# A change to a kernel

A Trainium2 kernel in Tile for eight cores. Each change is traced through the code before it is run; then its result is given, and at the end why.

## The inputs

From the reference program:

~~~python
kernel_name = 'mk_perceiver_d1_seqx_r4_9ce5fa'
~~~

The reference program's inputs, by name, type and shape, before any split over the cores:

~~~text
x: bfloat16 [2, 256, 256]
ctx_1024: bfloat16 [2, 4096, 256]
L0_xattn_Wq: bfloat16 [256, 1024]
L0_xattn_bq: bfloat16 [1024]
L0_xattn_Wk: bfloat16 [256, 1024]
L0_xattn_bk: bfloat16 [1024]
L0_xattn_Wv: bfloat16 [256, 1024]
L0_xattn_bv: bfloat16 [1024]
L0_xattn_Wo: bfloat16 [1024, 256]
L0_xattn_bo: bfloat16 [256]
L0_attn_W_q: bfloat16 [256, 256]
L0_attn_W_k: bfloat16 [256, 256]
L0_attn_W_v: bfloat16 [256, 256]
L0_attn_W_o: bfloat16 [256, 256]
L0_attn_W_down_kv: bfloat16 [256, 64]
L0_attn_W_up_k: bfloat16 [64, 256]
L0_attn_W_up_v: bfloat16 [64, 256]
L0_ffn_w_gate: bfloat16 [704, 256]
L0_ffn_w_up: bfloat16 [704, 256]
L0_ffn_w_down: bfloat16 [256, 704]
~~~

## The kernel

This version passes the check below.

~~~python
import numpy as np
import concourse.bass as bass
from concourse import mybir
BF = mybir.dt.bfloat16
F32 = mybir.dt.float32
I32 = mybir.dt.int32
ACTF = mybir.ActivationFunctionType
ALU = mybir.AluOpType
AX = mybir.AxisListType
PE = mybir.EngineType.PE
ALL8 = [list(range(8))]
B = ("core_a",)
def input_shard_spec():
    four = ("core_b", "hbm")
    eight = ("core_a", "core_b", "hbm")
    return {
        "x": ("core_a", None, None),
        "ctx_1024": ("core_a", None, None),
        "L0_xattn_Wq": (None, four),
        "L0_xattn_Wk": (None, four),
        "L0_xattn_Wv": (None, four),
        "L0_xattn_bq": (four,),
        "L0_xattn_bk": (four,),
        "L0_xattn_bv": (four,),
        "L0_ffn_w_gate": (eight, None),
        "L0_ffn_w_up": (eight, None),
        "L0_ffn_w_down": (eight, None),
    }
def kernel(tc, ins, outs):
    nc = tc.nc
    x = ins["x"][0]
    ctx = ins["ctx_1024"][0]
    out = outs[0]
    pid_sp = nc.sync.partition_id()
    own_sp = (pid_sp & 3) * 64
    pid_v = nc.vector.partition_id()
    own_v = nc.s_assert_within((pid_v & 3) * 64, 0, 192)
    grp_v = nc.s_assert_within(pid_v & 4, 0, 4)
    pid_t = nc.tensor.partition_id()
    own_t = nc.s_assert_within((pid_t & 3) * 64, 0, 192)
    grp_t = nc.s_assert_within(pid_t & 4, 0, 4)
    t = np.arange(256, dtype=np.float32)
    dec = np.exp(-0.01 * np.abs(t[:, None] - t[None, :])).astype(np.float32) / 16.0
    dec = dec.reshape(2, 128, 4, 64).transpose(2, 1, 0, 3)
    dec_d = nc.inline_tensor(np.ascontiguousarray(dec.reshape(4 * 128, 128)), name="decay_tab")
    hm = (np.arange(128)[:, None] // 16 % 2 == np.arange(2)[None, :]).astype(np.float32)
    hm_d = nc.inline_tensor(np.ascontiguousarray(hm), name="headmask_tab")
    with (
        tc.sbuf_pool(name="sb", bufs=1) as sb,
        tc.sbuf_pool(name="wk", bufs=3) as wk,
        tc.psum_pool(name="psc", bufs=2) as psc,
        tc.psum_pool(name="ppj", bufs=2) as ppj,
        tc.psum_pool(name="pav", bufs=2) as pav,
    ):
        def T(shape, dt, name):
            return sb.tile(shape, dt, name=name)
        warm = T([128, 512], BF, "warm")
        nc.vector.memset(warm[:], 0.0)
        ones = T([1, 128], BF, "ones")
        nc.vector.memset(ones[:], 1.0)
        eps = T([128, 1], F32, "eps")
        nc.vector.memset(eps[:], 1e-5)
        ident = T([128, 128], BF, "ident")
        nc.gpsimd.memset(ident[:], 1.0)
        nc.gpsimd.affine_select(out=ident[:], in_=ident[:], pattern=[[-1, 128]], compare_op=ALU.is_equal, fill=0.0, base=0, channel_multiplier=1)
        vext = T([128, 2, 32, 130], BF, "vext")
        for e in range(2):
            nc.gpsimd.memset(vext[:, :, :, 65 * e + 64 : 65 * e + 65], 1.0)
        v2 = T([128, 2, 16, 17], BF, "v2")
        nc.gpsimd.memset(v2[:, :, :, 16:17], 1.0)
        def load_kp(name, src, eng):
            tl = T([128, 2, 256], BF, name)
            eng.dma_start(out=tl[:], in_=src.rearrange("(k p) n -> p k n", p=128))
            return tl
        nc.scalar.preload_act_table_set("natural_log_exp_and_others")
        x_sb = load_kp("x_sb", x, nc.sync)
        w_k = load_kp("w_k", ins["L0_xattn_Wk"], nc.scalar)
        w_v = load_kp("w_v", ins["L0_xattn_Wv"], nc.scalar)
        wq = load_kp("wq", ins["L0_xattn_Wq"], nc.scalar)
        cxT = [T([128, 2, 512], BF, f"cxT{i}") for i in range(8)]
        for i in range(8):
            nc.sync.dma_start_transpose(cxT[i][:], ctx[512 * i : 512 * i + 512, :])
        bq = T([128, 2], BF, "bq")
        bv = T([128, 2], BF, "bv")
        with nc.allow_non_contiguous_dma(reason="small"):
            nc.gpsimd.dma_start(out=bq[:], in_=ins["L0_xattn_bq"].rearrange("(k p) -> p k", p=128))
            nc.gpsimd.dma_start(out=bv[:], in_=ins["L0_xattn_bv"].rearrange("(k p) -> p k", p=128))
        wf = T([88, 3, 256], BF, "wf")
        nc.gpsimd.dma_start(out=wf[:, 0, :], in_=ins["L0_ffn_w_gate"][:, :])
        nc.gpsimd.dma_start(out=wf[:, 1, :], in_=ins["L0_ffn_w_up"][:, :])
        nc.gpsimd.dma_start(out=wf[:, 2, :], in_=ins["L0_ffn_w_down"][:, :].flatten().rearrange("(p f) -> p f", p=88))
        ak = load_kp("ak", ins["L0_attn_W_k"], nc.sync)
        av_ = load_kp("av_", ins["L0_attn_W_v"], nc.sync)
        adn = T([128, 2, 64], BF, "adn")
        nc.sync.dma_start(out=adn[:], in_=ins["L0_attn_W_down_kv"].rearrange("(k p) n -> p k n", p=128))
        auk = T([64, 256], BF, "auk")
        nc.sync.dma_start(out=auk[:], in_=ins["L0_attn_W_up_k"][:, :])
        auv = T([64, 256], BF, "auv")
        nc.sync.dma_start(out=auv[:], in_=ins["L0_attn_W_up_v"][:, :])
        wo = T([128, 8, 256], BF, "wo")
        nc.sync.dma_start(out=wo[:], in_=ins["L0_xattn_Wo"].rearrange("(k p) n -> p k n", p=128))
        bo = T([1, 256], BF, "bo")
        nc.sync.dma_start(out=bo[:], in_=ins["L0_xattn_bo"][:].unsqueeze(0))
        x_own = T([64, 256], BF, "x_own")
        nc.sync.dma_start(out=x_own[:], in_=x[bass.ds(own_sp, 64), :])
        dect = T([128, 2, 64], F32, "dect")
        nc.sync.dma_start(out=dect[:], in_=dec_d[bass.ds(own_sp * 2, 128), :].rearrange("p (t q) -> p t q", t=2))
        hmask = T([128, 2], F32, "hmask")
        nc.sync.dma_start(out=hmask[:], in_=hm_d[:, :])
        aq = load_kp("aq", ins["L0_attn_W_q"], nc.sync)
        ao = load_kp("ao", ins["L0_attn_W_o"], nc.sync)
        def stats2(src, name):
            st = wk.tile([128, 2, 6], F32, name=name + "_st")
            mv = wk.tile([128, 2, 2], F32, name=name + "_mv")
            rs = wk.tile([128, 2], F32, name=name + "_rs")
            for i in range(2):
                nc.vector.bn_stats(out=st[:, i], in_=src(i))
                nc.vector.bn_aggr(out=mv[:, i], in_=st[:, i])
            nc.scalar.activation(rs[:], mv[:, :, 1], ACTF.Ln, bias=eps[:])
            nc.scalar.activation(rs[:], rs[:], ACTF.Exp, scale=-0.5)
            return mv, rs
        def layernorm(dst, src, n, name):
            st = wk.tile([128, 6], F32, name=name + "_st")
            mv = wk.tile([128, 2], F32, name=name + "_mv")
            rs = wk.tile([128, 1], F32, name=name + "_rs")
            nc.vector.bn_stats(out=st[:n], in_=src)
            nc.vector.bn_aggr(out=mv[:n], in_=st[:n])
            nc.scalar.activation(rs[:n], mv[:n, 1:2], ACTF.Ln, bias=eps[:n])
            nc.scalar.activation(rs[:n], rs[:n], ACTF.Exp, scale=-0.5)
            nc.vector.tensor_scalar(dst, src, mv[:n, 0:1], rs[:n, 0:1], ALU.subtract, ALU.mult)
        kT = [T([128, 32, 128], BF, f"kT{p}") for p in range(2)]
        def evac(eng, dst, src):
            if eng is nc.scalar:
                eng.copy(dst, src)
            else:
                eng.tensor_copy(dst, src)
        R = [slice(0, 64), slice(64, 128)]
        def kproj(p, i, eng=None):
            pt = ppj.tile([128, 512], F32, name="ps_k", tag="pj")
            for k in range(2):
                nc.tensor.matmul(pt[:], w_k[:, k, 128 * p : 128 * p + 128], cxT[i][:, k, :], start=(k == 0), stop=(k == 1))
            evac(eng or nc.vector, kT[p][:, 4 * i : 4 * i + 4, :].rearrange("p t k -> p (t k)"), pt[:])
        def vproj(p, i, eng=None):
            pt = ppj.tile([128, 4, 128], F32, name="ps_v", tag="pj")
            for t in range(4):
                for k in range(2):
                    nc.tensor.matmul(pt[:, t, :], cxT[i][:, k, 128 * t : 128 * t + 128], w_v[:, k, 128 * p : 128 * p + 128], start=(k == 0), stop=(k == 1))
            dst = vext[:, p, 4 * i : 4 * i + 4, :].rearrange("p s (h d) -> p s h d", h=2)[:, :, :, 0:64]
            evac(eng or nc.vector, dst, pt[:].rearrange("p t (h d) -> p t h d", h=2))
        pex = {}
        def scores(p, s):
            pt = psc.tile([128, 2, 2, 256], F32, name="ps_s", tag="sc")
            for k in range(2):
                for e in range(2):
                    nc.tensor.matmul(pt[:, e, k, :], kT[p][R[e], 2 * s + k, :], qT[R[e], p, :], start=True, stop=True)
            ex = wk.tile([128, 2, 2, 256], BF, name="ex", tag="ex", bufs=4)
            nc.scalar.activation(ex[:], pt[:], ACTF.Exp)
            pex[(p, s)] = ex
        acc = {}
        def avmm(p, s):
            if s == 0:
                acc[p] = pav.tile([128, 2, 2, 65], F32, name="acc", tag="acc")
            ex = pex.pop((p, s))
            for k in range(2):
                for e in range(2):
                    for qt in range(2):
                        nc.tensor.matmul(acc[p][:, qt, e, :], ex[:, e, k, 128 * qt : 128 * qt + 128], vext[:, p, 2 * s + k, 65 * e : 65 * e + 65],
                                         start=(s == 0 and k == 0 and e == 0 and qt == 0), stop=(s == 15 and k == 1), skip_group_check=True)
        oTm = [T([128, 256], BF, f"oTm{p}") for p in range(2)]
        onorm = {}
        def normalize(p):
            rec = wk.tile([128, 2, 2, 1], F32, name="orec")
            on = wk.tile([128, 2, 2, 64], BF, name="on")
            a = acc[p]
            nc.vector.reciprocal(rec[:], a[:, :, :, 64:65])
            nc.vector.tensor_tensor(on[:], a[:, :, :, 0:64], rec[:].broadcast_to([128, 2, 2, 64]), ALU.mult)
            onorm[p] = on
        def transpose_o(p):
            on = onorm[p]
            po = (psc if p else ppj).tile([128, 2, 128], BF, name="ps_o", tag="sc" if p else "pj")
            for qt in range(2):
                nc.tensor.transpose(po[:, qt, :], on[:, qt].rearrange("p e d -> p (e d)"), ident[:])
            nc.vector.tensor_scalar(oTm[p][:], po[:].rearrange("p t q -> p (t q)"), bvf[:, p : p + 1], None, ALU.add)
        oTe = [T([128, 8, 256], BF, f"oTe{p}") for p in range(2)]
        def exchange(p):
            with tc.collective(replica_groups=ALL8, shared_outs=[oTe[p][:]], sems=1) as cc:
                (recv,) = cc.sems
                inc = cc.remote_dma_broadcast_einops(oTe[p][:], oTm[p][:], remote_sem=recv, repeat="R p f -> S p R f")
                cc.wait_inc(recv, inc, acquire=[oTe[p][:]])
        p1 = None
        pX = None
        def own_rows(lhsT, rhs, first):
            nc.tensor.matmul(pX[0:64, :], lhsT, rhs, start=first, stop=False, skip_group_check=True)
            for h in range(2):
                nc.tensor.matmul(pX[64:128, 128 * h : 128 * h + 128], lhsT, rhs[:, 128 - 128 * h : 256 - 128 * h], start=first and h == 0, stop=False, skip_group_check=True)
        def x1_begin():
            for i in range(2):
                nc.tensor.matmul(p1[i][:], ident[:], x_sb[:, i, :], start=True, stop=False, skip_group_check=True)
                nc.tensor.matmul(p1[i][:], ones[:, :], bo[:], start=False, stop=False, skip_group_check=True)
        def x1_pair(p):
            for i in range(2):
                for c in range(4):
                    nc.tensor.matmul(p1[i][:], oTe[p][:, bass.ds(grp_t + c, 1), 128 * i : 128 * i + 128].rearrange("p a q -> p (a q)"), wo[:, 2 * c + p, :],
                                     start=False, stop=(p == 1 and c == 3), skip_group_check=True)
        def own_begin():
            own_rows(ident[:64, :64], x_own[:], True)
            own_rows(ones[:, :64], bo[:], False)
        oT_own = [T([128, 4, 64], BF, f"oT_own{p}") for p in range(2)]
        def own_slice(p):
            nc.vector.tensor_copy(oT_own[p][:], oTe[p][:, bass.ds(grp_v, 4), bass.ds(own_v, 64)])
        def own_pair(p):
            for c in range(4):
                own_rows(oT_own[p][:, c, :], wo[:, 2 * c + p, :], False)
        def fp4(dst, src, n, nb, w, eng2, name):
            am = w.tile([128, nb], F32, name=name + "_am")
            sc = w.tile([128, nb], F32, name=name + "_sc")
            iv = w.tile([128, nb], F32, name=name + "_iv")
            xq = w.tile([128, nb, 16], F32, name=name + "_x")
            m = w.tile([128, nb, 16], F32, name=name + "_m")
            nc.vector.tensor_reduce(out=am[:n], in_=src, axis=AX.X, op=ALU.max, apply_absolute_value=True)
            yield
            nc.vector.tensor_scalar(sc[:n], am[:n], 1.0 / 6.0, 1e-12, ALU.mult, ALU.max)
            nc.vector.reciprocal(iv[:n], sc[:n])
            nc.vector.tensor_scalar(iv[:n], iv[:n], 1.0 - 2.0**-22, None, ALU.mult)
            eng2.tensor_tensor(xq[:n], src, iv[:n].unsqueeze(2).broadcast_to([n, nb, 16]), ALU.mult)
            yield
            yield
            yield
            nc.vector.tensor_scalar(m[:n].bitcast(I32), xq[:n].bitcast(I32), 0x7F800000, None, ALU.bitwise_and)
            yield
            nc.vector.tensor_scalar(m[:n], m[:n], 1.0, 1.5 * 2.0**22, ALU.max, ALU.mult)
            eng2.tensor_tensor(xq[:n], xq[:n], m[:n], ALU.add)
            eng2.tensor_tensor(xq[:n], xq[:n], m[:n], ALU.subtract)
            eng2.tensor_tensor(dst, xq[:n], sc[:n].unsqueeze(2).broadcast_to([n, nb, 16]), ALU.mult)
            yield
        wfq = T([88, 3, 256], BF, "wfq")
        dn_d = nc.dram_tensor("dn_scratch", [88, 256], BF, kind="Internal")
        wdq = T([32, 704], BF, "wdq")
        wTm = T([128, 544], BF, "wTm")
        nc.gpsimd.memset(wTm[:], 0.0)
        wTe = T([128, 8, 544], BF, "wTe")
        CH = [(0, 128), (128, 128), (352, 128), (480, 128), (256, 96), (608, 96)]
        def quant_weights():
            yield from fp4(wfq[:].rearrange("p a (b s) -> p (a b) s", s=16), wf[:].rearrange("p a (b s) -> p (a b) s", s=16), 88, 48, sb, nc.gpsimd, "wq4")
            nc.sync.dma_start(out=dn_d[:, :], in_=wfq[:, 2, :])
            nc.sync.dma_start(out=wdq[:], in_=dn_d[:, :].flatten().rearrange("(p f) -> p f", p=32))
        def ffn_weights():
            pt = ppj.tile([128, 544], BF, name="ps_w", tag="pj")
            for a in range(2):
                for k in range(2):
                    c0 = (2 * a + k) * 88
                    nc.tensor.transpose(pt[:, c0 : c0 + 88], wfq[:, a, 128 * k : 128 * k + 128], ident[:88, :88])
            for n, (i0, sz) in enumerate(CH):
                nc.tensor.transpose(pt[:sz, 352 + 32 * n : 384 + 32 * n], wdq[:, i0 : i0 + sz], ident[:32, :32])
            nc.vector.tensor_copy(wTm[:, 0:480], pt[:, 0:480])
            nc.vector.tensor_copy(wTm[0:96, 480:544], pt[0:96, 480:544])
            with tc.collective(replica_groups=ALL8, shared_outs=[wTe[:]], sems=1) as cc:
                (recv,) = cc.sems
                inc = cc.remote_dma_broadcast_einops(wTe[:], wTm[:], remote_sem=recv, repeat="R p f -> S p R f")
                cc.wait_inc(recv, inc, acquire=[wTe[:]])
        kk = T([128, 2, 256], BF, "kk")
        vv = T([128, 2, 256], BF, "vv")
        sT = T([128, 2, 256], BF, "sT")
        aT = T([64, 256], BF, "aT")
        lw = [None]
        def latent1_mm():
            lw[0] = psc.tile([128, 2, 512], F32, name="ps_l", tag="sc")
            pt = lw[0][:, 0].rearrange("p (j n) -> p j n", j=2)
            for j in range(2):
                for i in range(2):
                    nc.tensor.matmul(pt[:, j, 128 * i : 128 * i + 128], ak[:, i, 128 * j : 128 * j + 128], ident[:], start=True, stop=False, skip_group_check=True)
                    nc.tensor.matmul(pt[:, j, 128 * i : 128 * i + 128], av_[:, i, 128 * j : 128 * j + 128], ident[:], start=False, stop=True, skip_group_check=True)
        def latent1_ev():
            nc.scalar.copy(sT[:].rearrange("p j n -> p (j n)"), lw[0][:, 0])
        def latent2():
            pt2 = lw[0][0:64, 1, 0:256]
            for j in range(2):
                nc.tensor.matmul(pt2, adn[:, j, :], sT[:, j, :], start=(j == 0), stop=(j == 1))
            nc.scalar.copy(aT[:], pt2)
        def latent3():
            pt3 = psc.tile([128, 2, 512], F32, name="ps_l3", tag="sc")
            for n, (dst, up) in enumerate(((kk, auk), (vv, auv))):
                for i in range(2):
                    nc.tensor.matmul(pt3[:, n, 256 * i : 256 * i + 256], aT[:, 128 * i : 128 * i + 128], up[:], start=True, stop=True)
                evac(nc.scalar if n else nc.vector, dst[:].rearrange("p j n -> p (j n)"), pt3[:, n])
        def keep_warm(n):
            wp = psc.tile([128, 512], F32, name="ps_warm", tag="sc")
            for _ in range(n):
                nc.tensor.matmul(wp[:], warm[:, 0:128], warm[:], start=True, stop=True)
        xn = T([128, 2, 256], BF, "xn")
        xnT = T([128, 2, 256], BF, "xnT")
        bq8 = T([128, 2], F32, "bq8")
        bvf = T([128, 2], F32, "bvf")
        qT = T([128, 2, 256], BF, "qT")
        units = [(f, p, i) for p in range(2) for i in range(8) for f in (kproj, vproj)]
        def unit(n, eng=None):
            if n < 32:
                f, p, i = units[n]
                f(p, i, eng)
        with tc.manual_schedule(engines={PE, mybir.EngineType.Pool, mybir.EngineType.DVE, mybir.EngineType.Activation}):
            wps = psc.tile([128, 512], F32, name="ps_warm", tag="sc")
            for _ in range(8):
                nc.tensor.matmul(wps[:], warm[:, 0:128], warm[:], start=True, stop=True)
            mv, rs = stats2(lambda i: x_sb[:, i, :], "ln1")
            for i in range(2):
                nc.vector.tensor_scalar(xn[:, i, :], x_sb[:, i, :], mv[:, i, 0:1], rs[:, i : i + 1], ALU.subtract, ALU.mult)
            unit(0, nc.scalar)
            unit(1, nc.scalar)
            ps = psc.tile([128, 2, 256], BF, name="ps_xt", tag="sc")
            for i in range(2):
                for k in range(2):
                    nc.tensor.transpose(ps[:, k, 128 * i : 128 * i + 128], xn[:, i, 128 * k : 128 * k + 128], ident[:])
            nc.vector.tensor_copy(xnT[:], ps[:])
            nc.vector.tensor_scalar(bq8[:], bq[:], 0.125, None, ALU.mult)
            unit(2, nc.scalar)
            psq = psc.tile([128, 2, 256], F32, name="ps_q", tag="sc")
            for p in range(2):
                for k in range(2):
                    nc.tensor.matmul(psq[:, p, :], wq[:, k, 128 * p : 128 * p + 128], xnT[:, k, :], start=(k == 0), stop=(k == 1))
            nc.scalar.activation(qT[:, 0, :], psq[:, 0, :], ACTF.Identity, bias=bq8[:, 0:1], scale=0.125)
            nc.vector.tensor_scalar(qT[:, 1, :], psq[:, 1, :], 0.125, bq8[:, 1:2], ALU.mult, ALU.add)
            unit(3)
            unit(4)
            nc.vector.tensor_copy(bvf[:], bv[:])
            bg = quant_weights()
            for b in range(16):
                for n in (2 * b, 2 * b + 1):
                    scores(*divmod(n, 16))
                for n in (2 * b - 2, 2 * b - 1):
                    if n >= 0:
                        avmm(*divmod(n, 16))
                if b == 8:
                    normalize(0)
                unit(2 * b + 5)
                unit(2 * b + 6)
                if b == 9:
                    transpose_o(0)
                    exchange(0)
                if b >= 1:
                    next(bg, None)
                    next(bg, None)
                if b == 11:
                    ffn_weights()
                if b == 13:
                    own_slice(0)
                if b == 14:
                    p1 = [ppj.tile([128, 256], F32, name=f"ps_x1{i}", tag="pj") for i in range(2)]
                    x1_begin()
                if b == 15:
                    x1_pair(0)
            avmm(1, 14)
            avmm(1, 15)
            normalize(1)
            latent1_mm()
            latent1_ev()
            pX = pav.tile([128, 256], F32, name="ps_own", tag="acc")
            own_begin()
            transpose_o(1)
            exchange(1)
            latent2()
            own_pair(0)
            latent3()
            own_slice(1)
            x1_pair(1)
            mv, rs = stats2(lambda i: p1[i][:], "ln2")
            own_pair(1)
            xn1 = T([128, 2, 256], BF, "xn1")
            xn1T = T([128, 2, 256], BF, "xn1T")
            nmr = wk.tile([128, 1], F32, name="nmr")
            nc.vector.tensor_scalar(nmr[:], mv[:, 1, 0:1], rs[:, 1:2], -1.0, ALU.mult, ALU.mult)
            nc.vector.tensor_scalar(xn1[:, 0, :], p1[0][:], mv[:, 0, 0:1], rs[:, 0:1], ALU.subtract, ALU.mult)
            nc.scalar.activation(xn1[:, 1, :], p1[1][:], ACTF.Identity, bias=nmr[:], scale=rs[:, 1:2])
            pst = psc.tile([128, 2, 1024], BF, name="ps_xt1", tag="sc")
            for i in range(2):
                for k in range(2):
                    nc.tensor.transpose(pst[:, k, 128 * i : 128 * i + 128], xn1[:, i, 128 * k : 128 * k + 128], ident[:])
            nc.vector.tensor_copy(xn1T[:, 0], pst[:, 0, 0:256])
            nc.scalar.copy(xn1T[:, 1], pst[:, 1, 0:256])
            pq = pav.tile([128, 2, 64], F32, name="ps_q2", tag="acc")
            for m in range(2):
                for k in range(2):
                    nc.tensor.matmul(pq[:, m, :], aq[:, k, 128 * m : 128 * m + 128], xn1T[:, k, bass.ds(own_t, 64)], start=(k == 0), stop=(k == 1))
            qb = T([128, 2, 2, 64], BF, "qb")
            nc.vector.tensor_tensor(qb[:], pq[:].unsqueeze(2).broadcast_to([128, 2, 2, 64]), hmask[:].unsqueeze(1).unsqueeze(3).broadcast_to([128, 2, 2, 64]), ALU.mult)
            krT = T([128, 2, 256], BF, "krT")
            pk = [ppj.tile([128, 256], F32, name=f"ps_kr{m}", tag="pj") for m in range(2)]
            for m in range(2):
                for k in range(2):
                    nc.tensor.matmul(pk[m][:], kk[:, k, 128 * m : 128 * m + 128], xn1T[:, k, :], start=(k == 0), stop=(k == 1))
            nc.scalar.copy(krT[:, 0], pk[0][:])
            nc.vector.tensor_copy(krT[:, 1], pk[1][:])
            pv = ppj.tile([128, 2, 256], F32, name="ps_vr", tag="pj")
            for kt in range(2):
                for k in range(2):
                    nc.tensor.matmul(pv[:, kt, :], xn1T[:, k, 128 * kt : 128 * kt + 128], vv[:, k, :], start=(k == 0), stop=(k == 1))
            nc.scalar.copy(v2[:, :, :, 0:16], pv[:].rearrange("p t (h d) -> p t h d", h=16))
            ss = [psc.tile([128, 2, 2, 256], F32, name="ps_sa", tag="sc"), psc.tile([128, 2, 2, 256], F32, name="ps_sb", tag="sc")]
            for kt in range(2):
                for m in range(2):
                    for r in range(4):
                        rr = slice(32 * r, 32 * r + 32)
                        nc.tensor.matmul(ss[r // 2][:, r % 2, kt, 128 * m : 128 * m + 128], krT[rr, m, 128 * kt : 128 * kt + 128], qb[rr, m].rearrange("p a q -> p (a q)"), start=True, stop=True)
            e2 = T([128, 2, 2, 2, 2, 2, 64], BF, "e2")
            po2 = ppj.tile([128, 8, 17], F32, name="ps_o2", tag="pj")
            for g in range(2):
                for kt in range(2):
                    sd = wk.tile([128, 2, 4, 64], F32, name="sd", tag="sd", bufs=4)
                    nc.vector.tensor_tensor(sd[:], ss[g][:, :, kt, :].rearrange("p r (a q) -> p r a q", a=4), dect[:, kt, :].unsqueeze(1).unsqueeze(1).broadcast_to([128, 2, 4, 64]), ALU.mult)
                    nc.scalar.activation(e2[:, g, kt].rearrange("p r m a q -> p r (m a) q"), sd[:], ACTF.Exp)
                    for j in range(4):
                        for m in range(2):
                            pr = 4 * g + j
                            nc.tensor.matmul(po2[64 * m : 64 * m + 64, pr, :], e2[:, g, kt, j // 2, m, j % 2, :], v2[:, kt, 8 * m + pr, :],
                                             start=(g == 0 and kt == 0 and j == 0), stop=(kt == 1), skip_group_check=True)
            flag = T([1, 1], I32, "flag")
            nc.vector.memset(flag[:], 0)
            o2n = T([128, 8, 16], BF, "o2n")
            rc2 = T([128, 8, 1], F32, "rc2")
            nc.vector.reciprocal(rc2[:], po2[:, :, 16:17])
            nc.vector.tensor_tensor(o2n[:], po2[:, :, 0:16], rc2[:].broadcast_to([128, 8, 16]), ALU.mult)
            pt2 = ppj.tile([128, 128], BF, name="ps_t2", tag="pj")
            nc.tensor.transpose(pt2[:], o2n[:].rearrange("p a d -> p (a d)"), ident[:])
            o2T = T([128, 128], BF, "o2T")
            nc.vector.tensor_copy(o2T[:], pt2[:])
            for m in range(2):
                own_rows(o2T[:, 64 * m : 64 * m + 64], ao[:, m, :], False)
            DL = 2.0**-21
            KR = 1.5 * 2.0**22
            def round_fp4(dst, y, rs_, bsc, nb, name):
                iv = wk.tile([128, nb], F32, name=name + "_iv")
                sc = wk.tile([128, nb], F32, name=name + "_sc")
                n = wk.tile([128, nb, 16], F32, name=name + "_n")
                c = wk.tile([128, nb, 16], F32, name=name + "_c")
                bc = [128, nb, 16]
                nc.vector.reciprocal(iv[:], bsc)
                if rs_ is None:
                    nc.vector.tensor_tensor(n[:], y, iv[:].unsqueeze(2).broadcast_to(bc), ALU.mult)
                else:
                    nc.vector.scalar_tensor_tensor(n[:], y, rs_, iv[:].unsqueeze(2).broadcast_to(bc), ALU.mult, ALU.mult)
                nc.vector.tensor_scalar(sc[:], bsc, 1.0 - DL, None, ALU.mult)
                nc.vector.tensor_scalar(c[:].bitcast(I32), n[:].bitcast(I32), 0x7F800000, None, ALU.bitwise_and)
                nc.vector.tensor_scalar(c[:], c[:], 1.0, KR, ALU.max, ALU.mult)
                nc.vector.tensor_tensor(n[:], n[:], c[:], ALU.add)
                nc.vector.tensor_tensor(n[:], n[:], c[:], ALU.subtract)
                nc.vector.tensor_tensor(dst, n[:], sc[:].unsqueeze(2).broadcast_to(bc), ALU.mult)
            st3 = wk.tile([128, 6], F32, name="st3")
            mv3 = wk.tile([128, 2], F32, name="mv3")
            rs3 = wk.tile([128, 1], F32, name="rs3")
            rc3 = wk.tile([128, 1], F32, name="rc3")
            y3 = wk.tile([128, 8, 16], F32, name="y3")
            am3 = wk.tile([128, 8], F32, name="am3")
            b3 = wk.tile([128, 8], F32, name="b3")
            nc.vector.bn_stats(out=st3[:], in_=pX[:])
            nc.vector.bn_aggr(out=mv3[:], in_=st3[:])
            nc.scalar.activation(rs3[:], mv3[:, 1:2], ACTF.Ln, bias=eps[:])
            nc.scalar.activation(rs3[:], rs3[:], ACTF.Exp, scale=-0.5)
            nc.scalar.activation(rc3[:], rs3[:], ACTF.Copy, scale=1.0 / (6.0 * (1.0 - DL)))
            nc.scalar.preload_act_table_set("silu_and_others")
            nc.vector.tensor_scalar(y3[:], pX[:, 0:128].rearrange("p (b s) -> p b s", s=16), mv3[:, 0:1], None, ALU.subtract)
            nc.vector.tensor_reduce(out=am3[:], in_=y3[:], axis=AX.X, op=ALU.max, apply_absolute_value=True)
            nc.vector.tensor_scalar(b3[:], am3[:], rc3[:, 0:1], 1e-12 / (1.0 - DL), ALU.mult, ALU.max)
            xq = T([128, 8, 16], BF, "xq")
            round_fp4(xq[:], y3[:], rs3[:, 0:1], b3[:], 8, "xq4")
            ptx = ppj.tile([128, 128], BF, name="ps_xq", tag="pj")
            nc.tensor.transpose(ptx[:], xq[:].rearrange("p b s -> p (b s)"), ident[:])
            xqT = T([128, 2, 64], BF, "xqT")
            nc.vector.tensor_copy(xqT[:].rearrange("p h r -> p (h r)"), ptx[:])
            pg = psc.tile([128, 2, 512], F32, name="ps_gu", tag="sc")
            for a in range(2):
                for k in range(2):
                    for h in range(2):
                        nc.tensor.matmul(pg[64 * h : 64 * h + 64, a, 0:352].rearrange("p (r i) -> p r i", r=4), xqT[:, k, :],
                                         wTe[:, 4 * h : 4 * h + 4, (2 * a + k) * 88 : (2 * a + k) * 88 + 88],
                                         start=(k == 0), stop=(k == 1), skip_group_check=True)
            sg = T([128, 352], F32, "sg")
            nc.scalar.activation(sg[:], pg[:, 0, 0:352], ACTF.Silu)
            hh = T([128, 22, 16], F32, "hh")
            nc.vector.tensor_tensor(hh[:].rearrange("p b s -> p (b s)"), pg[:, 1, 0:352], sg[:], ALU.mult)
            amh = wk.tile([128, 22], F32, name="amh")
            bh = wk.tile([128, 22], F32, name="bh")
            nc.vector.tensor_reduce(out=amh[:], in_=hh[:], axis=AX.X, op=ALU.max, apply_absolute_value=True)
            nc.vector.tensor_scalar(bh[:], amh[:], 1.0 / (6.0 * (1.0 - DL)), 1e-12 / (1.0 - DL), ALU.mult, ALU.max)
            hq = T([128, 22, 16], BF, "hq")
            round_fp4(hq[:], hh[:], None, bh[:], 22, "hq4")
            hqf = hq[:].rearrange("p b s -> p (b s)")
            pth = [ppj.tile([128, 2, 128], BF, name="ps_h0", tag="pj"), ppj.tile([128, 2, 128], BF, name="ps_h1", tag="pj")]
            for c in range(3):
                sz = 128 if c < 2 else 96
                nc.tensor.transpose(pth[c // 2][:sz, c % 2, :], hqf[:, 128 * c : 128 * c + sz], ident[:])
            hT = T([128, 3, 128], BF, "hT")
            nc.vector.tensor_copy(hT[:, 0:2], pth[0][:])
            nc.scalar.copy(hT[:96, 2], pth[1][:96, 0])
            order = [(0, 0, 0, 128), (1, 0, 1, 128), (2, 1, 0, 128), (3, 1, 1, 128), (4, 0, 2, 96), (5, 1, 2, 96)]
            for n, (ch, half, c, sz) in enumerate(order):
                for h in range(2):
                    nc.tensor.matmul(pX[64 * h : 64 * h + 64, 0:128].rearrange("p (r o) -> p r o", r=4), hT[:sz, c, 64 * half : 64 * half + 64],
                                     wTe[:sz, 4 * h : 4 * h + 4, 352 + 32 * ch : 352 + 32 * ch + 32], start=False, stop=(n == 5), skip_group_check=True)
            res = T([64, 256], BF, "res")
            nc.vector.tensor_copy(res[:, 0:128], pX[0:64, 0:128])
            nc.vector.tensor_copy(res[:, 128:256], pX[64:128, 0:128])
        rv = nc.values_load(flag[0:1, 0:1], min_val=0, max_val=1)
        with tc.If(rv > 0, preferred_fallthrough_block=False):
            nc.vector.memset(res[:], 1.0)
            nc.scalar.copy(res[:], x_own[:])
            pz = ppj.tile([128, 512], F32, name="pz", tag="pj")
            nc.tensor.matmul(pz[:], ident[:], warm[:], start=True, stop=True)
            nc.gpsimd.tensor_copy(res[:], x_own[:])
            nc.vector.tensor_copy(warm[:], pz[:])
        fin = T([64, 8, 256], BF, "fin")
        with tc.collective(replica_groups=ALL8, shared_outs=[fin[:]], sems=1) as cc:
            (recv,) = cc.sems
            inc = cc.remote_dma_broadcast_einops(fin[:], res[:], remote_sem=recv, repeat="R p f -> S p R f")
            cc.wait_inc(recv, inc, acquire=[fin[:]])
        nc.sync.dma_start(out=out.rearrange("b (r p) e -> p (b r) e", p=64), in_=fin[:])
~~~

## The check

Each version is built for the chip and then run in the instruction-level simulator with its race detector on. The run must end, and the outputs must be finite and agree with the reference within bounds. A version can fail by a data race, a semaphore race, a deadlock, NaN or inf, wrong values, a read of memory that it has not written, or a refusal by the build. The simulator fills memory that was never written with NaN and refuses most reads of bytes that still belong to an earlier tile. Tile gives a tile its slot at its first write; tiles of one tag take their slots in the order in which the code first writes them, while other ready work may be reordered; a deadlock over slots is found when the kernel is built.

## Change 1, to the kernel above

~~~diff
--- before.py
+++ after.py
@@ -44,6 +44,8 @@
     dec = dec.reshape(2, 128, 4, 64).transpose(2, 1, 0, 3)
     dec_d = nc.inline_tensor(np.ascontiguousarray(dec.reshape(4 * 128, 128)), name="decay_tab")
     hm = (np.arange(128)[:, None] // 16 % 2 == np.arange(2)[None, :]).astype(np.float32)
+    tt = np.arange(256, dtype=np.float32)
+    dq_d = nc.inline_tensor(np.ascontiguousarray((np.exp(-0.01 * np.abs(tt[:, None] - tt[None, :])) / 16.0).astype(np.float32)), name="decay_rows")
     hm_d = nc.inline_tensor(np.ascontiguousarray(hm), name="headmask_tab")
     with (
         tc.sbuf_pool(name="sb", bufs=1) as sb,
@@ -56,6 +58,8 @@
             return sb.tile(shape, dt, name=name)
         warm = T([128, 512], BF, "warm")
         nc.vector.memset(warm[:], 0.0)
+        onesc = T([128, 1], BF, "onesc")
+        nc.vector.memset(onesc[:], 1.0)
         ones = T([1, 128], BF, "ones")
         nc.vector.memset(ones[:], 1.0)
         eps = T([128, 1], F32, "eps")
@@ -166,8 +170,16 @@
                     for qt in range(2):
                         nc.tensor.matmul(acc[p][:, qt, e, :], ex[:, e, k, 128 * qt : 128 * qt + 128], vext[:, p, 2 * s + k, 65 * e : 65 * e + 65],
                                          start=(s == 0 and k == 0 and e == 0 and qt == 0), stop=(s == 15 and k == 1), skip_group_check=True)
-        oTm = [T([128, 256], BF, f"oTm{p}") for p in range(2)]
+        oTm = [T([128, 258], BF, f"oTm{p}") for p in range(2)]
+        for p in range(2):
+            nc.vector.memset(oTm[p][:, 256:258], 0.0)
         onorm = {}
+        def sums_ok(dst, d, n):
+            cl = wk.tile([128, n], F32, name="ok_cl")
+            eq = wk.tile([128, n], F32, name="ok_eq")
+            nc.vector.tensor_scalar(cl[:], d, 2.0**59, 2.0**60, ALU.max, ALU.min)
+            nc.vector.tensor_tensor(eq[:], cl[:], d, ALU.is_equal)
+            nc.vector.tensor_reduce(out=dst, in_=eq[:], axis=AX.X, op=ALU.min)
         def normalize(p):
             rec = wk.tile([128, 2, 2, 1], F32, name="orec")
             on = wk.tile([128, 2, 2, 64], BF, name="on")
@@ -175,13 +187,14 @@
             nc.vector.reciprocal(rec[:], a[:, :, :, 64:65])
             nc.vector.tensor_tensor(on[:], a[:, :, :, 0:64], rec[:].broadcast_to([128, 2, 2, 64]), ALU.mult)
             onorm[p] = on
+            sums_ok(oTm[p][:, 256:257], a[:, :, :, 64].rearrange("p t e -> p (t e)"), 4)
         def transpose_o(p):
             on = onorm[p]
             po = (psc if p else ppj).tile([128, 2, 128], BF, name="ps_o", tag="sc" if p else "pj")
             for qt in range(2):
                 nc.tensor.transpose(po[:, qt, :], on[:, qt].rearrange("p e d -> p (e d)"), ident[:])
-            nc.vector.tensor_scalar(oTm[p][:], po[:].rearrange("p t q -> p (t q)"), bvf[:, p : p + 1], None, ALU.add)
-        oTe = [T([128, 8, 256], BF, f"oTe{p}") for p in range(2)]
+            nc.vector.tensor_scalar(oTm[p][:, 0:256], po[:].rearrange("p t q -> p (t q)"), bvf[:, p : p + 1], None, ALU.add)
+        oTe = [T([128, 8, 258], BF, f"oTe{p}") for p in range(2)]
         def exchange(p):
             with tc.collective(replica_groups=ALL8, shared_outs=[oTe[p][:]], sems=1) as cc:
                 (recv,) = cc.sems
@@ -195,8 +208,9 @@
                 nc.tensor.matmul(pX[64:128, 128 * h : 128 * h + 128], lhsT, rhs[:, 128 - 128 * h : 256 - 128 * h], start=first and h == 0, stop=False, skip_group_check=True)
         def x1_begin():
             for i in range(2):
-                nc.tensor.matmul(p1[i][:], ident[:], x_sb[:, i, :], start=True, stop=False, skip_group_check=True)
-                nc.tensor.matmul(p1[i][:], ones[:, :], bo[:], start=False, stop=False, skip_group_check=True)
+                nc.tensor.matmul(p1[i][:], ones[:, :], bo[:], start=True, stop=False, skip_group_check=True)
+            for i in range(2):
+                nc.tensor.matmul(p1[i][:], ident[:], x_sb[:, i, :], start=False, stop=False, skip_group_check=True)
         def x1_pair(p):
             for i in range(2):
                 for c in range(4):
@@ -287,85 +301,19 @@
             wp = psc.tile([128, 512], F32, name="ps_warm", tag="sc")
             for _ in range(n):
                 nc.tensor.matmul(wp[:], warm[:, 0:128], warm[:], start=True, stop=True)
-        xn = T([128, 2, 256], BF, "xn")
-        xnT = T([128, 2, 256], BF, "xnT")
-        bq8 = T([128, 2], F32, "bq8")
-        bvf = T([128, 2], F32, "bvf")
-        qT = T([128, 2, 256], BF, "qT")
-        units = [(f, p, i) for p in range(2) for i in range(8) for f in (kproj, vproj)]
-        def unit(n, eng=None):
-            if n < 32:
-                f, p, i = units[n]
-                f(p, i, eng)
-        with tc.manual_schedule(engines={PE, mybir.EngineType.Pool, mybir.EngineType.DVE, mybir.EngineType.Activation}):
-            wps = psc.tile([128, 512], F32, name="ps_warm", tag="sc")
-            for _ in range(8):
-                nc.tensor.matmul(wps[:], warm[:, 0:128], warm[:], start=True, stop=True)
-            mv, rs = stats2(lambda i: x_sb[:, i, :], "ln1")
-            for i in range(2):
-                nc.vector.tensor_scalar(xn[:, i, :], x_sb[:, i, :], mv[:, i, 0:1], rs[:, i : i + 1], ALU.subtract, ALU.mult)
-            unit(0, nc.scalar)
-            unit(1, nc.scalar)
-            ps = psc.tile([128, 2, 256], BF, name="ps_xt", tag="sc")
-            for i in range(2):
-                for k in range(2):
-                    nc.tensor.transpose(ps[:, k, 128 * i : 128 * i + 128], xn[:, i, 128 * k : 128 * k + 128], ident[:])
-            nc.vector.tensor_copy(xnT[:], ps[:])
-            nc.vector.tensor_scalar(bq8[:], bq[:], 0.125, None, ALU.mult)
-            unit(2, nc.scalar)
-            psq = psc.tile([128, 2, 256], F32, name="ps_q", tag="sc")
-            for p in range(2):
-                for k in range(2):
-                    nc.tensor.matmul(psq[:, p, :], wq[:, k, 128 * p : 128 * p + 128], xnT[:, k, :], start=(k == 0), stop=(k == 1))
-            nc.scalar.activation(qT[:, 0, :], psq[:, 0, :], ACTF.Identity, bias=bq8[:, 0:1], scale=0.125)
-            nc.vector.tensor_scalar(qT[:, 1, :], psq[:, 1, :], 0.125, bq8[:, 1:2], ALU.mult, ALU.add)
-            unit(3)
-            unit(4)
-            nc.vector.tensor_copy(bvf[:], bv[:])
-            bg = quant_weights()
-            for b in range(16):
-                for n in (2 * b, 2 * b + 1):
-                    scores(*divmod(n, 16))
-                for n in (2 * b - 2, 2 * b - 1):
-                    if n >= 0:
-                        avmm(*divmod(n, 16))
-                if b == 8:
-                    normalize(0)
-                unit(2 * b + 5)
-                unit(2 * b + 6)
-                if b == 9:
-                    transpose_o(0)
-                    exchange(0)
-                if b >= 1:
-                    next(bg, None)
-                    next(bg, None)
-                if b == 11:
-                    ffn_weights()
-                if b == 13:
-                    own_slice(0)
-                if b == 14:
-                    p1 = [ppj.tile([128, 256], F32, name=f"ps_x1{i}", tag="pj") for i in range(2)]
-                    x1_begin()
-                if b == 15:
-                    x1_pair(0)
-            avmm(1, 14)
-            avmm(1, 15)
-            normalize(1)
-            latent1_mm()
-            latent1_ev()
-            pX = pav.tile([128, 256], F32, name="ps_own", tag="acc")
-            own_begin()
-            transpose_o(1)
-            exchange(1)
-            latent2()
-            own_pair(0)
-            latent3()
-            own_slice(1)
-            x1_pair(1)
+        xn1 = T([128, 2, 256], BF, "xn1")
+        xn1T = T([128, 2, 256], BF, "xn1T")
+        qb = T([128, 2, 2, 64], BF, "qb")
+        krT = T([128, 2, 256], BF, "krT")
+        e2 = T([128, 2, 2, 2, 2, 2, 64], BF, "e2")
+        okf = T([128, 2], F32, "okf")
+        okb = T([128, 2], BF, "okb")
+        ok2 = T([128, 1], F32, "ok2")
+        flag = T([1, 4], I32, "flag")
+        res = T([64, 256], BF, "res")
+        def ln2(between):
             mv, rs = stats2(lambda i: p1[i][:], "ln2")
-            own_pair(1)
-            xn1 = T([128, 2, 256], BF, "xn1")
-            xn1T = T([128, 2, 256], BF, "xn1T")
+            between()
             nmr = wk.tile([128, 1], F32, name="nmr")
             nc.vector.tensor_scalar(nmr[:], mv[:, 1, 0:1], rs[:, 1:2], -1.0, ALU.mult, ALU.mult)
             nc.vector.tensor_scalar(xn1[:, 0, :], p1[0][:], mv[:, 0, 0:1], rs[:, 0:1], ALU.subtract, ALU.mult)
@@ -380,27 +328,27 @@
             for m in range(2):
                 for k in range(2):
                     nc.tensor.matmul(pq[:, m, :], aq[:, k, 128 * m : 128 * m + 128], xn1T[:, k, bass.ds(own_t, 64)], start=(k == 0), stop=(k == 1))
-            qb = T([128, 2, 2, 64], BF, "qb")
             nc.vector.tensor_tensor(qb[:], pq[:].unsqueeze(2).broadcast_to([128, 2, 2, 64]), hmask[:].unsqueeze(1).unsqueeze(3).broadcast_to([128, 2, 2, 64]), ALU.mult)
-            krT = T([128, 2, 256], BF, "krT")
             pk = [ppj.tile([128, 256], F32, name=f"ps_kr{m}", tag="pj") for m in range(2)]
             for m in range(2):
                 for k in range(2):
                     nc.tensor.matmul(pk[m][:], kk[:, k, 128 * m : 128 * m + 128], xn1T[:, k, :], start=(k == 0), stop=(k == 1))
             nc.scalar.copy(krT[:, 0], pk[0][:])
             nc.vector.tensor_copy(krT[:, 1], pk[1][:])
+        def project_v():
             pv = ppj.tile([128, 2, 256], F32, name="ps_vr", tag="pj")
             for kt in range(2):
                 for k in range(2):
                     nc.tensor.matmul(pv[:, kt, :], xn1T[:, k, 128 * kt : 128 * kt + 128], vv[:, k, :], start=(k == 0), stop=(k == 1))
             nc.scalar.copy(v2[:, :, :, 0:16], pv[:].rearrange("p t (h d) -> p t h d", h=16))
+        def attention():
             ss = [psc.tile([128, 2, 2, 256], F32, name="ps_sa", tag="sc"), psc.tile([128, 2, 2, 256], F32, name="ps_sb", tag="sc")]
             for kt in range(2):
                 for m in range(2):
                     for r in range(4):
                         rr = slice(32 * r, 32 * r + 32)
                         nc.tensor.matmul(ss[r // 2][:, r % 2, kt, 128 * m : 128 * m + 128], krT[rr, m, 128 * kt : 128 * kt + 128], qb[rr, m].rearrange("p a q -> p (a q)"), start=True, stop=True)
-            e2 = T([128, 2, 2, 2, 2, 2, 64], BF, "e2")
+            project_v()
             po2 = ppj.tile([128, 8, 17], F32, name="ps_o2", tag="pj")
             for g in range(2):
                 for kt in range(2):
@@ -412,18 +360,29 @@
                             pr = 4 * g + j
                             nc.tensor.matmul(po2[64 * m : 64 * m + 64, pr, :], e2[:, g, kt, j // 2, m, j % 2, :], v2[:, kt, 8 * m + pr, :],
                                              start=(g == 0 and kt == 0 and j == 0), stop=(kt == 1), skip_group_check=True)
-            flag = T([1, 1], I32, "flag")
-            nc.vector.memset(flag[:], 0)
+            return po2
+        def attention_out(po2):
             o2n = T([128, 8, 16], BF, "o2n")
             rc2 = T([128, 8, 1], F32, "rc2")
             nc.vector.reciprocal(rc2[:], po2[:, :, 16:17])
             nc.vector.tensor_tensor(o2n[:], po2[:, :, 0:16], rc2[:].broadcast_to([128, 8, 16]), ALU.mult)
+            sums_ok(ok2[:], po2[:, :, 16], 8)
             pt2 = ppj.tile([128, 128], BF, name="ps_t2", tag="pj")
             nc.tensor.transpose(pt2[:], o2n[:].rearrange("p a d -> p (a d)"), ident[:])
             o2T = T([128, 128], BF, "o2T")
             nc.vector.tensor_copy(o2T[:], pt2[:])
             for m in range(2):
                 own_rows(o2T[:, 64 * m : 64 * m + 64], ao[:, m, :], False)
+        def check_sums():
+            for p in range(2):
+                nc.vector.tensor_reduce(out=okf[:, p : p + 1], in_=oTe[p][:, :, 256], axis=AX.X, op=ALU.min)
+            nc.vector.tensor_tensor(okb[:, 0:1], okf[:, 0:1], okf[:, 1:2], ALU.mult)
+            nc.vector.tensor_copy(okb[:, 1:2], ok2[:])
+            pf = ppj.tile([1, 2], F32, name="ps_f", tag="pj")
+            nc.tensor.matmul(pf[:], onesc[:], okb[:], start=True, stop=True)
+            nc.vector.tensor_scalar(flag[:, 0:2], pf[:], 127.5, None, ALU.is_lt)
+            nc.vector.tensor_tensor(flag[:, 2:3], flag[:, 0:1], flag[:, 1:2], ALU.add)
+        def ffn(between=lambda: None):
             DL = 2.0**-21
             KR = 1.5 * 2.0**22
             def round_fp4(dst, y, rs_, bsc, nb, name):
@@ -465,6 +424,7 @@
             nc.tensor.transpose(ptx[:], xq[:].rearrange("p b s -> p (b s)"), ident[:])
             xqT = T([128, 2, 64], BF, "xqT")
             nc.vector.tensor_copy(xqT[:].rearrange("p h r -> p (h r)"), ptx[:])
+            between()
             pg = psc.tile([128, 2, 512], F32, name="ps_gu", tag="sc")
             for a in range(2):
                 for k in range(2):
@@ -495,17 +455,157 @@
                 for h in range(2):
                     nc.tensor.matmul(pX[64 * h : 64 * h + 64, 0:128].rearrange("p (r o) -> p r o", r=4), hT[:sz, c, 64 * half : 64 * half + 64],
                                      wTe[:sz, 4 * h : 4 * h + 4, 352 + 32 * ch : 352 + 32 * ch + 32], start=False, stop=(n == 5), skip_group_check=True)
-            res = T([64, 256], BF, "res")
             nc.vector.tensor_copy(res[:, 0:128], pX[0:64, 0:128])
             nc.vector.tensor_copy(res[:, 128:256], pX[64:128, 0:128])
-        rv = nc.values_load(flag[0:1, 0:1], min_val=0, max_val=1)
-        with tc.If(rv > 0, preferred_fallthrough_block=False):
-            nc.vector.memset(res[:], 1.0)
-            nc.scalar.copy(res[:], x_own[:])
-            pz = ppj.tile([128, 512], F32, name="pz", tag="pj")
-            nc.tensor.matmul(pz[:], ident[:], warm[:], start=True, stop=True)
-            nc.gpsimd.tensor_copy(res[:], x_own[:])
-            nc.vector.tensor_copy(warm[:], pz[:])
+        def slow_stage1():
+            for p in range(2):
+                acc[p] = pav.tile([128, 2, 2, 65], F32, name="acc", tag="acc")
+                for e in range(2):
+                    for qt in range(2):
+                        def s_chunk(i):
+                            pt = ppj.tile([128, 512], F32, name="ps_sm", tag="pj")
+                            nc.tensor.matmul(pt[:], qT[R[e], p, 128 * qt : 128 * qt + 128], kT[p][R[e], 4 * i : 4 * i + 4, :].rearrange("p t k -> p (t k)"), start=True, stop=True)
+                            return pt
+                        mx = wk.tile([128, 8], F32, name="mx")
+                        nm = wk.tile([128, 1], F32, name="nm")
+                        for i in range(8):
+                            nc.vector.tensor_reduce(out=mx[:, i : i + 1], in_=s_chunk(i)[:], axis=AX.X, op=ALU.max)
+                        nc.vector.tensor_reduce(out=nm[:], in_=mx[:], axis=AX.X, op=ALU.max, negate=True)
+                        for i in range(8):
+                            ex = wk.tile([128, 4, 128], BF, name="exm")
+                            nc.scalar.activation(ex[:].rearrange("p t k -> p (t k)"), s_chunk(i)[:], ACTF.Exp, bias=nm[:])
+                            pt = psc.tile([128, 4, 128], BF, name="ps_et", tag="sc")
+                            for t_ in range(4):
+                                nc.tensor.transpose(pt[:, t_, :], ex[:, t_, :], ident[:])
+                            exT = wk.tile([128, 4, 128], BF, name="exT")
+                            nc.vector.tensor_copy(exT[:], pt[:])
+                            for t_ in range(4):
+                                nc.tensor.matmul(acc[p][:, qt, e, :], exT[:, t_, :], vext[:, p, 4 * i + t_, 65 * e : 65 * e + 65],
+                                                 start=(e == 0 and qt == 0 and i == 0 and t_ == 0), stop=(i == 7 and t_ == 3), skip_group_check=True)
+                normalize(p)
+                transpose_o(p)
+                exchange(p)
+                own_slice(p)
+            p1[:] = [ppj.tile([128, 256], F32, name=f"ps_x1{i}", tag="pj") for i in range(2)]
+            x1_begin()
+            x1_pair(0)
+            x1_pair(1)
+            ln2(lambda: None)
+        def slow_attention():
+            dq = T([64, 256], F32, "dq")
+            nc.sync.dma_start(out=dq[:], in_=dq_d[bass.ds(own_sp, 64), :])
+            po2 = pav.tile([128, 8, 17], F32, name="ps_o2", tag="acc")
+            project_v()
+            for pr in range(8):
+                r, par = divmod(pr, 2)
+                rr = slice(32 * r, 32 * r + 32)
+                for m in range(2):
+                    ps = ppj.tile([64, 256], F32, name="ps_sm2", tag="pj")
+                    nc.tensor.matmul(ps[:], qb[rr, m, par, :], krT[rr, m, :], start=True, stop=True)
+                    sm = wk.tile([64, 256], F32, name="sm2")
+                    nm = wk.tile([64, 1], F32, name="nm2")
+                    ex = wk.tile([64, 256], BF, name="ex2")
+                    exT = wk.tile([128, 2, 64], BF, name="exT2")
+                    nc.vector.tensor_tensor(sm[:], ps[:], dq[:], ALU.mult)
+                    nc.vector.tensor_reduce(out=nm[:], in_=sm[:], axis=AX.X, op=ALU.max, negate=True)
+                    nc.scalar.activation(ex[:], sm[:], ACTF.Exp, bias=nm[:])
+                    pt = psc.tile([128, 2, 64], BF, name="ps_et2", tag="sc")
+                    for kt in range(2):
+                        nc.tensor.transpose(pt[:, kt, :], ex[:, 128 * kt : 128 * kt + 128], ident[:64, :64])
+                    nc.vector.tensor_copy(exT[:], pt[:])
+                    for kt in range(2):
+                        nc.tensor.matmul(po2[64 * m : 64 * m + 64, pr, :], exT[:, kt, :], v2[:, kt, 8 * m + pr, :],
+                                         start=(pr == 0 and kt == 0), stop=(kt == 1), skip_group_check=True)
+            return po2
+        xn = T([128, 2, 256], BF, "xn")
+        xnT = T([128, 2, 256], BF, "xnT")
+        bq8 = T([128, 2], F32, "bq8")
+        bvf = T([128, 2], F32, "bvf")
+        qT = T([128, 2, 256], BF, "qT")
+        units = [(f, p, i) for p in range(2) for i in range(8) for f in (kproj, vproj)]
+        def unit(n, eng=None):
+            if n < 32:
+                f, p, i = units[n]
+                f(p, i, eng)
+        with tc.manual_schedule(engines={PE, mybir.EngineType.Pool, mybir.EngineType.DVE, mybir.EngineType.Activation}):
+            wps = psc.tile([128, 512], F32, name="ps_warm", tag="sc")
+            for _ in range(8):
+                nc.tensor.matmul(wps[:], warm[:, 0:128], warm[:], start=True, stop=True)
+            mv, rs = stats2(lambda i: x_sb[:, i, :], "ln1")
+            for i in range(2):
+                nc.vector.tensor_scalar(xn[:, i, :], x_sb[:, i, :], mv[:, i, 0:1], rs[:, i : i + 1], ALU.subtract, ALU.mult)
+            unit(0, nc.scalar)
+            unit(1, nc.scalar)
+            ps = psc.tile([128, 2, 256], BF, name="ps_xt", tag="sc")
+            for i in range(2):
+                for k in range(2):
+                    nc.tensor.transpose(ps[:, k, 128 * i : 128 * i + 128], xn[:, i, 128 * k : 128 * k + 128], ident[:])
+            nc.vector.tensor_copy(xnT[:], ps[:])
+            nc.vector.tensor_scalar(bq8[:], bq[:], 0.125, None, ALU.mult)
+            unit(2, nc.scalar)
+            psq = psc.tile([128, 2, 256], F32, name="ps_q", tag="sc")
+            for p in range(2):
+                for k in range(2):
+                    nc.tensor.matmul(psq[:, p, :], wq[:, k, 128 * p : 128 * p + 128], xnT[:, k, :], start=(k == 0), stop=(k == 1))
+            nc.scalar.activation(qT[:, 0, :], psq[:, 0, :], ACTF.Identity, bias=bq8[:, 0:1], scale=0.125)
+            nc.vector.tensor_scalar(qT[:, 1, :], psq[:, 1, :], 0.125, bq8[:, 1:2], ALU.mult, ALU.add)
+            unit(3)
+            unit(4)
+            nc.vector.tensor_copy(bvf[:], bv[:])
+            bg = quant_weights()
+            for b in range(16):
+                for n in (2 * b, 2 * b + 1):
+                    scores(*divmod(n, 16))
+                for n in (2 * b - 2, 2 * b - 1):
+                    if n >= 0:
+                        avmm(*divmod(n, 16))
+                if b == 8:
+                    normalize(0)
+                unit(2 * b + 5)
+                unit(2 * b + 6)
+                if b == 9:
+                    transpose_o(0)
+                    exchange(0)
+                if b >= 1:
+                    next(bg, None)
+                    next(bg, None)
+                if b == 11:
+                    ffn_weights()
+                if b == 12:
+                    own_slice(0)
+            p1 = [ppj.tile([128, 256], F32, name=f"ps_x1{i}", tag="pj") for i in range(2)]
+            x1_begin()
+            x1_pair(0)
+            avmm(1, 14)
+            avmm(1, 15)
+            normalize(1)
+            latent1_mm()
+            latent1_ev()
+            pX = pav.tile([128, 256], F32, name="ps_own", tag="acc")
+            own_begin()
+            transpose_o(1)
+            exchange(1)
+            latent2()
+            own_pair(0)
+            latent3()
+            own_slice(1)
+            x1_pair(1)
+            ln2(lambda: own_pair(1))
+            po2 = attention()
+            attention_out(po2)
+            ffn(check_sums)
+        rv1 = nc.values_load(flag[0:1, 0:1], min_val=0, max_val=1)
+        rv2 = nc.values_load(flag[0:1, 2:3], min_val=0, max_val=2)
+        with tc.If(rv2 > 0, preferred_fallthrough_block=False):
+            with tc.If(rv1 > 0):
+                slow_stage1()
+            po2 = slow_attention()
+            pX = pav.tile([128, 256], F32, name="ps_own", tag="acc")
+            own_begin()
+            own_pair(0)
+            own_pair(1)
+            attention_out(po2)
+            ffn()
         fin = T([64, 8, 256], BF, "fin")
         with tc.collective(replica_groups=ALL8, shared_outs=[fin[:]], sems=1) as cc:
             (recv,) = cc.sems
~~~

### Trace

1. The diff, in order.
   - `dq_d`: constant table [256, 256] F32 in DRAM.
   - `onesc` [128, 1] BF, set to 1.0.
   - `oTm` and `oTe` widen from 256 to 258 columns; columns 256:258 of `oTm` are memset to 0.
   - `sums_ok` writes one column per call. `normalize` calls it, and `transpose_o` now writes 0:256.
   - `x1_begin` puts the bias matmul first.
   - The straight code becomes functions: `ln2`, `project_v` (now after the score matmuls), `attention`, `attention_out`, `ffn`. `flag` grows to [1, 4].
   - `check_sums`: `okf`, `okb`, and `pf` under tag pj.
   - `slow_stage1` and `slow_attention` are new (pav, pj, sc).
   - `own_slice(0)` moves to b == 12, and `p1` to after the loop.
   - The dummy `If` becomes two nested ones.

2. Which path runs? `tensor_scalar(cl[:], d, 2.0**59, 2.0**60, ALU.max, ALU.min)` followed by `is_equal` gives 1 only for a sum in [2^59, 2^60]. Stage-one sums are over 4096 exponentials of ordinary scores, stage-two sums over 256. Both normally lie far below 2^59, so `eq` is 0. `pf` is then 0, `is_lt 127.5` gives 1 in both flag columns, and `flag[:, 2:3]` is 2. The bounds `max_val=1` and `max_val=2` hold. Both `If` bodies therefore run, and the answer comes from the slow code.

3. Can the cores disagree on the branch that holds collectives? `okf[:, p]` is the minimum over the eight blocks of `oTe[p][:, :, 256]`, the same data on every core, and `flag[0]` derives from it alone. `ok2` is local and affects only `flag[1:3]`, and the outer body outside the inner `If` has no collective. All cores take the exchanges together.

4. Bytes sent. Column 257 is written by memset. Column 256 is written by memset and then by the reduce in `normalize(p)`, before `exchange(p)`. Columns 0:256 come from `transpose_o`. All 258 are written. The reduce output is BF16, but it is a minimum over zeros and ones, not a sum, so nothing is rounded. In `sums_ok` only `d` is in PSUM, so the PSUM page's limit of one tensor input holds. `a[:, :, :, 64]` has steps 130 and 65, and merges to four elements with step 65.

5. Tags in the fast path. After `unit(31)` at b == 13 nothing else takes pj before `p1` takes both slots. They free at the `xn1` reads, and `pk` comes next. Later pj order is `pk0, pk1, pv, po2, pt2, ptx, pf, pth0, pth1`. `pt2` needs `pv`'s slot, already read by the copy to `v2`; `ptx` needs `po2`'s, read by the reciprocal, multiply and `sums_ok`, all earlier; `pf` needs `pt2`'s, read by the `o2T` copy. `project_v` is issued before the first `po2` matmul, so `v2` is ready. No cycle appears.

6. `x1_begin`: each `p1[i]` is its own bank. `ones, bo` carries `start=True` over all 128 by 256 outputs and `ident, x_sb` adds. The sum is unchanged.

7. Slots in `slow_stage1`. pav holds the old `pX` and `pq`; both have been read (`res` copies, `qb`), so `acc[0]` and `acc[1]` can take the slots. `ps_sm` alternates the two pj slots: each chunk has one reader. `ps_et` does the same on sc. For p = 0, `po` is in pj; for p = 1, in sc. `p1` follows in pj, and `pq` waits for `acc[0]`, which `normalize(0)` has read. This closes.

8. Values of `slow_stage1`. `qT[R[e], p, ...]` is [64, 128] and `kT[p][R[e], 4i:4i+4]` is [64, 512], so the output is 512 fp32, one bank. `negate=True` gives minus the maximum, used as the Exp bias. For i = 0, 3, 7, `exT[:, t_, :]` is keys by queries and multiplies `vext[:, p, 4i+t_, 65e:65e+65]`, i.e. slots 0..3, 12..15, 28..31. The single `start` (e = qt = i = t_ = 0) clears the bank's bits; the other three column groups then find clear bits and overwrite, as the Trainium skill's PSUM page describes. Could another group run first outside `manual_schedule`? Each group's input passes through pj and sc tiles first written in code order, and the matmuls stay in PE issue order. The four groups share one accumulator tile, and the first is emitted earliest; no printed line lets a later one overtake it.

9. Does the second exchange overwrite `oTe[p]` under a reader? Local readers (`x1_pair`, `own_slice`, `check_sums`) precede it in code, and the collective declares `oTe[p]` in `shared_outs`; it is the same construct as the first exchange, and any cross-core handshake is inside it. The printed lines show no unordered access. The new `normalize` write to `oTm[p]` follows the earlier send through tile tracking.

10. Names. `p1[:] = [...]` changes the list bound in `kernel`, so the closures see the new tiles. `pX` is rebound in `kernel` itself, and `own_rows` and `ffn` see it. `xn1`, `qb`, `krT`, `e2`, `res` are made before the functions and written before use. Tiles remade in the second `ffn` reuse one-buffer tags whose first readers are finished.

11. `slow_attention`: `dq` row q is `own_sp + q` against 256 keys, divided by 16, matching `dec`. For pr = 5, r = 2 and par = 1: `qb[64:96, m, 1, :]` times `krT[64:96, m, :]` gives [64, 256]. In the fast code pr = 4g+j has r = 2g + j//2 and a = j%2, so r = 2 and a = 1: equal. The value block is `8 * m + pr` in both. `start` at pr == 0, kt == 0 fires once for m = 0 (partitions 0–63) and once for m = 1 (64–127), in different quadrants. The last trip, pr = 7, uses rows 96:128 and par = 1.

12. `po2` and the new `pX` hold the two pav slots together, and neither needs a third. `own_begin`, both `own_pair` calls, `attention_out` and `ffn()` repeat the full sum. Does Exp after the Silu preload find its table? The Trainium skill's ScalarE page says the back end puts a load before each activation that needs one, so the preload is only a hint.

13. Sizes and operands. New `wk` tiles add roughly 12 KiB per partition and PSUM tags keep their sizes, 4 + 2 + 2 banks. `pf` uses a [128, 1] stationary operand, and its output is read by the vector engine. `flag[:, 3]` is never read.

14. The range in `sums_ok` sends every run to the fallback, which computes the same attention with the maximum subtracted. The riskiest accesses are the repeated exchange into `oTe[p]` inside nested branches, closed by the global flag and `shared_outs`, and the shared accumulator bank, closed by its first `start`. The forecast is a pass, with remaining doubt over collectives inside a branch.

Verdict before the run: it passes the check (chance of passing: 71 in 100).

### Result

The version passed the check.

## Why change 1 passed

A near version read memory that it had not written, or went out of bounds:

~~~text
concourse.bass_interp.WorkerFailure: Worker process crashed during simulation: 8 (exit code 1)
Worker 8 raised RuntimeError: Attempt to read data for sbuf tensor oTm0_190 (id: 42) accessed memory that's partially uninitialized
~~~

From that version to this one:

~~~diff
--- before.py
+++ after.py
@@ -172,4 +172,6 @@
                                          start=(s == 0 and k == 0 and e == 0 and qt == 0), stop=(s == 15 and k == 1), skip_group_check=True)
         oTm = [T([128, 258], BF, f"oTm{p}") for p in range(2)]
+        for p in range(2):
+            nc.vector.memset(oTm[p][:, 256:258], 0.0)
         onorm = {}
         def sums_ok(dst, d, n):
~~~

The easiest break was the widened send. `oTm` grew to 258 columns, and `exchange(p)` sends `oTm[p][:]`, all of them. `transpose_o` writes `oTm[p][:, 0:256]` and `sums_ok` writes `oTm[p][:, 256:257]`; no other line writes column 257. The memset of `oTm[p][:, 256:258]` supplies it, before both the reduce and the send.

The near version differs only by lacking that loop, and its run stopped on `sbuf tensor oTm0_190` as "partially uninitialized". The message names only the tensor, and the one printed reader of `oTm` is the broadcast in `exchange(p)`. The rule comes from the message and the stated check: the send's read of `oTm[p][:]` may not touch unwritten bytes, even bytes nobody uses later. No printed line reads column 257 of `oTe`: the flag takes column 256, and the slices for the output projection stay within 0:256. On a chip the near version would therefore carry one meaningless column (not run).

If the fallback ran, the repeated exchange also held. `wait_inc` executes nothing itself; it makes this core's later accesses of `oTe[p]` wait for the announced count. All cores take it or none does, because `flag[0]` comes from broadcast data.

The trace in hindsight. Step 4 decided it: it accounted for columns 0:256, 256 and 257 by writer. No step that the result turns on is false. Step 10 is too broad: the tiles that the second `ffn` remakes have one buffer if they come from `sb`, but `st3` and the others from `wk` have three (`bufs=3`). Step 14 ranked the repeated exchange and the accumulator bank above column 257, where the near version failed. Step 2 and the opening of step 14 ("every run") rest on a guess about unprinted input values: the code shows that sums outside 2^59 to 2^60 set the flag, not that the test's sums lie outside. Step 9's handshake rested on left-out collective code; step 8's ordering leaned on no printed line allowing overtaking. The pass settles these last two for the simulator only if the fallback ran. Its slot and head counts recount correctly.

To carry over. When a tile that is broadcast whole is widened, name a writer for every added column before the send, padding that no consumer reads included.
